# A change to a kernel

A Trainium2 kernel in raw Bass. Each change is traced through the code before it is run; then its result is given, and at the end why.

## The inputs

The reference program's inputs, by name, type and shape:

~~~text
L0_attn_x: float32 [16, 256, 128]
L0_attn_W_theta: float32 [32, 128]
L0_attn_W_phi: float32 [32, 128]
L0_attn_W_g: float32 [128, 128]
L0_ffn_w1_w: float32 [512, 128]
L0_ffn_w1_s: float32 [512]
L0_ffn_w2_w: float32 [512, 128]
L0_ffn_w2_s: float32 [512]
L0_ffn_h1_w: float32 [512, 512]
L0_ffn_h1_s: float32 [512]
L0_ffn_h2_w: float32 [512, 512]
L0_ffn_h2_s: float32 [512]
L0_ffn_w3_w: float32 [128, 512]
L0_ffn_w3_s: float32 [128]
L1_attn_W_Q: float32 [128, 128]
L1_attn_W_K: float32 [128, 128]
L1_attn_W_V: float32 [128, 128]
L1_attn_W_O: float32 [128, 128]
L1_ffn_Wr: float32 [8, 128]
L1_ffn_A: float32 [8, 64, 128]
L1_ffn_Bw: float32 [8, 128, 64]
~~~

## The kernel

This version passes the check below. Parts that the changes do not touch are left out, as marked.

~~~python
from contextlib import ExitStack
from dataclasses import dataclass, field
import numpy as np
import concourse.bass as bass
from concourse import mybir
F32 = mybir.dt.float32
F32R = mybir.dt.float32r
BF16 = mybir.dt.bfloat16
ALU = mybir.AluOpType
ACT = mybir.ActivationFunctionType
AX = mybir.AxisListType.X
NB = 16
S = 256
D = 128
HID = 512
NC = 8
TC = 512
NH = 16
DHEAD = 8
EPS = 1e-5
NEG = -1.0e30
SCALE = float(1.0 / np.sqrt(np.float32(DHEAD)))
PARTS = [(0, 1024), (1024, 3072), (3072, 5632)]
# ... lines 24 to 44 left out
TAKES = {
    "weights": [("V", 2.0, 2.1)], "scan": [("A", 1.9, 2.0)], "second_parts": [("V", 0.6, 0.6)],
    "flag": [("P", 0.1, 0.2), ("V", 0.1, 0.15)], "mark": [("P", 0.1, 0.1)],
    "stat": [("V", 1.39, 1.48)], "power": [("G", 1.02, 1.03)], "scaled": [("V", 0.07, 0.15)],
    "norm": [("V", 0.51, 0.6), ("G", 1.54, 1.57)], "norm_a": [("A", 1.54, 1.65)],
    "xtf": [("P", 0.36, 0.6), ("A", 0.48, 0.59), ("V", 0.6, 0.69)], "xta": [("P", 0.36, 0.6), ("A", 0.48, 0.59)],
    "xtp": [("P", 0.36, 0.6), ("A", 0.48, 0.59)],
    "up": [("P", 0.92, 1.07)], "silu": [("A", 0.57, 0.68)], "mul": [("V", 0.66, 0.75)],
    "split": [("A", 0.49, 0.6), ("V", 0.6, 0.69)], "hid": [("P", 0.92, 1.07)], "gelu": [("A", 0.69, 0.66)],
    "down": [("P", 0.92, 1.07)], "y": [("A", 0.57, 0.67)], "back": [("P", 0.37, 0.6), ("V", 0.6, 0.68)],
    "theta": [("P", 0.98, 1.05), ("A", 0.48, 0.57)], "phi": [("P", 0.44, 0.71), ("A", 0.32, 0.43)],
    "pg": [("P", 0.99, 1.06), ("A", 0.26, 0.36)], "att0": [("P", 1.08, 1.15), ("V", 0.6, 0.68)],
    "table": [("P", 1.1, 1.3), ("V", 0.6, 0.68)], "logit": [("P", 0.37, 0.55), ("V", 0.85, 0.95)],
    "tanh": [("A", 0.09, 0.2)], "gate": [("V", 0.14, 0.23)], "pick": [("G", 2.75, 2.82)], "pick_b": [("G", 1.25, 1.3)],
    "expert": [("P", 0.42, 0.6), ("V", 0.33, 0.41)],
    "qk": [("P", 0.95, 1.02), ("V", 1.9, 2.05)], "turned": [("G", 1.23, 1.27)],
    "cast0": [("A", 0.52, 0.62), ("S", 0.95, 0.95), ("D", 2.5)], "rest0": [("G", 1.11, 1.16)],
    "cast1": [("A", 0.52, 0.62), ("S", 0.95, 0.95), ("D", 2.5)],
    "rest1": [("G", 1.12, 1.16), ("S", 0.95, 0.95), ("D", 2.3)], "reloc": [("S", 2.95, 2.95), ("D", 3.6)],
    "value": [("P", 0.83, 1.05), ("A", 0.48, 0.59)], "vexp": [("A", 0.31, 0.41)], "ones": [("G", 2.64, 2.7)],
    "pass1": [("P", 0.35, 0.51), ("V", 0.868, 0.95)], "peak": [("V", 0.88, 1.0)],
    "max_out": [("P", 0.22, 0.29), ("V", 0.2, 0.27), ("S", 1.18, 1.18), ("D", 3.2)],
    "pass2": [("P", 0.34, 0.5), ("A", 0.69, 0.81)],
    "weigh": [("P", 0.79, 0.86), ("A", 0.27, 0.38)], "ot_out": [("S", 0.45, 0.45), ("D", 6.6)],
    "vl_in": [("S", 1.12, 1.12), ("D", 3.7)], "recip": [("V", 1.66, 1.74)], "norm_out": [("G", 0.68, 0.72)],
    "proj": [("P", 0.64, 0.71), ("V", 0.33, 0.41)], "store": [("S", 0.9, 0.9)], "sel": [("S", 0.5, 0.5)],
    "spread": [("P", 3.6, 3.8), ("V", 2.15, 2.3)],
}
HOPS = {"P": 0.06, "V": 0.04, "A": 0.04, "G": 0.08, "S": 0.05}
BESIDE = ("norm",)
KINDS = {"up": "r", "hid": "r", "down": "r", "pass1": "h", "pass2": "h"}
TABLES = {"silu": "silu", "gelu": "gelu", "pass2": "exp"}
AHEAD = 0.0
KEPT = 4
QUEUED = 1.5
LEAD = 14
FILLED = 0.65
QUEUE = [(0, 0), (0, 1), (0, 2)] + [(p, c - 3 * p) for c in range(3, NC) for p in (0, 1)] + [(1, 5), (1, 6), (1, 7)]
class Ring:
    def __init__(self, ids):
        self.ids, self.i = list(ids), -1
        self.free = {k: [] for k in self.ids}
    def get(self, order):
        while True:
            for k in range(len(self.ids)):
                i = self.ids[(self.i + 1 + k) % len(self.ids)]
                free = self.free[i]
                if free is not None and order.left(free) <= order.clock["P"] + AHEAD:
                    self.i = self.ids.index(i)
                    self.free[i] = None
                    return i, free
            yield
class Order:
# ... lines 98 to 128 left out
    def put(self, name, **k):
        n = self.count.get(name, 0)
        self.count[name] = n + 1
        st = Step(name, n, **k)
        self.steps.append(st)
        src = list(st.src) if isinstance(st.src, (list, tuple)) else [st.src]
        if name in ("hid", "down"):
            src = src[st.x:st.x + 2]
        ready = max([s.at["A"] if s.name in ("cast0", "cast1") else s.done for s in src if s is not None]
                    + [self.left(st.emptied)])
        later = self.left(st.emptied2)
        t = ready
        for i, (eng, us, *way) in enumerate(TAKES[name]):
            if eng == "D":
                t += us
                continue
            if eng == "P":
                kind = KINDS.get(name, "f")
                self.clock["P"] += 0.08 * (kind != "h" and self.pe == "h")
                self.pe = kind
            if eng == "A":
                table = "gelu" if name == "tanh" and self.table == "silu" else TABLES.get(name, self.table)
                self.clock["A"] += 1.29 * (table != self.table)
                self.table = table
            if i or name == "up":
                t = max(t, later - 0.45 * (name == "up"))
            s0 = max((ready if name in BESIDE else t) + HOPS[eng], self.clock[eng])
            if eng == "P":
                self.fill(s0)
                self.idle_from = s0 + us
            self.note(eng, s0, s0 + us, name)
            self.clock[eng] = s0 + us
            t = st.at[eng] = s0 + way[0]
        st.done = max([t] + [st.at[e] for e in st.at if name in BESIDE])
        return st
    def fill(self, t):
        free = {b: f for b, f in [*enumerate(self.bank), *self.sr.free.items()] if f}
        if not free or not self.count.get("mark"):
            return
        b = min(free, key=lambda b: self.left(free[b]))
        n = int((t - max(self.idle_from, self.left(free[b]) + 0.06) - 0.15) * FILLED / 0.06)
        if n > 1:
            self.note("P", max(self.idle_from, self.left(free[b]) + 0.06), max(self.idle_from, self.left(free[b]) + 0.06) + 0.06 * n, "keep")
            k = self.count.get("keep", 0)
            self.count["keep"] = k + 1
            self.steps.insert(-1, Step("keep", k, x=n, b=b, emptied=free[b]))
    def note(self, eng, a, z, name):
        pass
    def left(self, steps):
        return max([s.at["A"] if s.name == "pass2" else s.at["V"] - 0.25 if s.name == "logit" else s.done
                    for s in steps or []] + [0.0])
    def add(self, prio, job):
        self.jobs.append((prio, len(self.steps), job))
    def run(self):
        while self.jobs:
            n = len(self.steps)
            self.jobs.sort(key=lambda j: (j[0]() if callable(j[0]) else j[0], j[1]))
            for j in list(self.jobs):
                if next(j[2], "end") == "end":
                    self.jobs.remove(j)
                if len(self.steps) > n:
                    break
            else:
                self.clock["P"] += 0.1
                assert self.clock["P"] < 1e4, "no job can go on"
    def until(self, t):
        while self.clock["P"] + AHEAD < t:
            yield
    def single(self):
        while True:
            ok = [b for b in range(6) if self.bank[b] is not None and self.left(self.bank[b]) <= self.clock["P"] + AHEAD]
            if ok:
                b = min(ok, key=lambda b: self.left(self.bank[b]))
                free, self.bank[b] = self.bank[b], None
                return b, free
            yield
    def pair(self, eng):
        while True:
            for b in (4, 2, 0):
                if self.clock[eng] < self.clock["P"] + QUEUED and self.bank[b] is not None and self.bank[b + 1] is not None and self.left(self.bank[b] + self.bank[b + 1]) <= self.clock["P"] + AHEAD:
                    return b
            yield
    def layer_norm(self, kind, c, src):
        i, free = yield from self.lnr.get(self)
        st = self.put("stat", kind=kind, c=c, i=i, emptied=free, src=src)
        yield from self.until(st.done - 0.5)
        st = self.put("power", kind=kind, c=c, i=i, src=st)
        yield from self.until(st.done - 0.3)
        if kind == "n":
            st = self.put("scaled", c=c, i=i, src=st)
        nm = self.put("norm_a" if kind == "n" else "norm", kind=kind, c=c, i=i, src=st)
        yield from self.until(nm.done)
        return i, nm
    def feed(self, s, box):
        p, c = box["ffn"]
        while p and c not in self.l0_done:
            yield
        i, nm = yield from self.layer_norm("f", c, None)
        b, free = yield from self.sr.get(self)
        xt = self.put("xtf", c=c, s=s, i=i, b=b, emptied=free, src=nm)
        self.lnr.free[i] = [xt]
        self.sr.free[b] = [xt]
        box["xt"] = xt
    def next_feed(self, s):
        if not self.queue:
            return None
        box = {"ffn": self.queue.pop(0)}
        self.add(1, self.feed(s, box))
        return box
# ... lines 238 to 302 left out
    def ending(self, p, c, b, mm):
        _, free = yield from self.yr.get(self)
        y = self.put("y", c=c, b=b, src=mm, emptied=free)
        self.bank[b] = [y]
        yield from self.until(y.done)
        b, free = yield from self.sr.get(self)
        bk = self.put("back", c=c, b=b, emptied=free, src=y)
        self.sr.free[b] = [bk]
        self.yr.free[0] = [bk]
        self.add(2, self.first_moe(c, bk) if p else self.attn0(c, bk))
    def normed_T(self, kind, c, src):
        yield from self.until(src.done - 0.5)
        i, nm = yield from self.layer_norm(kind, c, src)
        x, xfree = yield from self.xtr.get(self)
        b, free = yield from self.sr.get(self)
        xt = self.put("xta", c=c, i=i, x=x, b=b, emptied=free, emptied2=xfree, src=nm)
        self.lnr.free[i] = [xt]
        self.sr.free[b] = [xt]
        yield from self.until(xt.done)
        return x, xt
# ... lines 323 to 366 left out
    def first_moe(self, c, src):
        o = yield from self.moe(c, src, "m")
        yield from self.prepare(c, o)
# ... lines 370 to 403 left out
    def opening(self):
        for n in range(KEPT):
            m = 1 if n < 3 else 2
            while len(self.dead) < m:
                yield
            yield from self.until(self.dead[m - 1].done)
            self.qfree[n] = self.vfree[n] = [self.put("ones", i=n, x=m, src=self.dead[m - 1])]
        self.put("sel")
    def attend(self, u, prep, va):
        while self.turn["reloc"] != u or self.qfree[u % KEPT] is None:
# ... lines 414 to 424 left out
    def lead(self):
        return 5.5 if self.count.get("pass1", 0) < self.count.get("pass2", 0) + LEAD else 6.5
    def peaks(self, u, rl):
        while self.turn["peaks"] != u:
            yield
        yield from self.until(rl.done)
        for i in range(8):
            k = yield from self.pair("V")
            p1 = self.put("pass1", u=u, g=i, src=rl, b=k, emptied=self.bank[k] + self.bank[k + 1])
            self.bank[k] = self.bank[k + 1] = [p1]
            yield
        self.turn["peaks"] += 1
        self.add(3.5, self.maxima(u, p1))
    def maxima(self, u, p1):
        yield from self.until(p1.done - 0.3)
        pk = self.put("peak", u=u, src=p1, emptied=self.hmfree)
        yield from self.until(pk.done)
        b, free = yield from self.sr.get(self)
        mx = self.put("max_out", u=u, b=b, emptied=free, src=pk)
        self.hmfree = [mx]
        self.sr.free[b] = [mx]
        yield from self.until(mx.done)
        self.add(6, self.probs(u, mx))
# ... lines 448 to 465 left out
        self.qfree[u % KEPT] = [p2]
        self.turn["probs"] += 1
        for g in (2, 3):
            yield from self.until(ps[2 * g + 1].done)
            yield from self.weigh(u, g)
        self.vfree[u % KEPT] = [self.last_weigh]
        self.add(5, self.fin(u, self.last_weigh))
    def weigh(self, u, g):
        b, free = yield from self.sr.get(self)
        w = self.put("weigh", u=u, g=g, b=b, emptied=free, emptied2=self.otfree[u % 2])
        self.sr.free[b] = [w]
        self.pbfree[2 * g % 4] = self.pbfree[2 * g % 4 + 1] = [w]
        self.last_weigh = w
    def fin(self, u, w):
        yield from self.until(w.done)
        if u < NB - 1:
            o = self.put("ot_out", u=u, c=u // 2, src=w)
            self.otfree[u % 2] = [o]
        while self.vcfree[u % 2] is None:
            yield
        if u < NB - 1:
            yield from self.until(o.done - 0.5)
            ld = self.put("vl_in", u=u, src=o, emptied=self.vcfree[u % 2])
            self.vcfree[u % 2] = None
            yield from self.until(ld.done)
            rc = self.put("recip", u=u, src=ld)
            on = self.put("norm_out", u=u, src=rc)
        else:
            b, free = yield from self.sr.get(self)
            on = self.put("spread", u=u, b=b, src=w, emptied=free, emptied2=self.vcfree[u % 2])
            self.sr.free[b] = [on]
        yield from self.until(on.done)
        b, free = yield from self.sr.get(self)
        o = self.put("proj", c=u // 2, u=u, b=b, emptied=free, src=on)
        self.vcfree[u % 2] = [o]
        self.sr.free[b] = [o]
        self.outs[u // 2] += 1
        if self.outs[u // 2] == 2:
            o = yield from self.moe(u // 2, o, "n")
            yield from self.until(o.done)
            self.put("store", c=u // 2)
    def lay(self):
        self.put("weights", j=0)
        self.add(3, self.stream(0))
        self.add(3, self.stream(1))
        self.add(4, self.opening())
        self.run()
class Once:
    def __init__(self, e, seen=None):
        self.e, self.seen = e, dict(seen or {})
    def wait_ge(self, sem, n):
        if n > 0 and self.seen.get(id(sem), 0) < n:
            self.e.wait_ge(sem, n)
            self.seen[id(sem)] = n
def build(nc, I, out):
    order = Order()
    with ExitStack() as ctx:
        def sb(name, shape, dt=F32):
            return ctx.enter_context(nc.sbuf_tensor(name, shape, dt))
        def sem(name):
            return ctx.enter_context(nc.semaphore(name))
        X = sb("X", [128, 32, D])
        IDN = sb("IDN", [128, 128])
        IDB = sb("IDB", [128, 128], BF16)
        IM = sb("IM", [128, 2, 128], BF16)
        MK = sb("MK", [128, 2, 2, 128], BF16)
        ML = sb("ML", [128, 2, 2, 128], BF16)
        SC = sb("SC", [128, 17])
        TH = sb("TH", [128, 32])
        PG = sb("PG", [128, 160])
        WR = sb("WR", [128, 8])
        WQ = sb("WQ", [128, 3, 128])
        WO = sb("WO", [128, 128])
        COS = sb("COS", [128, S])
        SIN = sb("SIN", [128, S])
        MHALF = sb("MHALF", [128, 4])
        ST = sb("ST", [128, 3, 4, 6])
        MV = sb("MV", [128, 3, 4, 2])
        VE = sb("VE", [128, 3, 4])
        RS = sb("RS", [128, 3, 4])
        NR = sb("NR", [128, 3, 4])
        XN = sb("XN", [128, 3, 4, 128])
        XT = sb("XT", [128, 2, TC])
        TOP = sb("TOP", [128, 2, 2, 8])
        WHO = sb("WHO", [128, 2, 2, 8], mybir.dt.uint32)
        BOTH = sb("BOTH", [1, 2, 2, 2], mybir.dt.uint32)
        DF = sb("DF", [128, 2, 2])
        TT = sb("TT", [128, 2, 2])
        GS = sb("GS", [128, 2, 2, 2])
        PT = sb("PT", [128, 8, 128])
        WT = sb("WT", [128, 2, 128])
        WB = sb("WB", [128, 2, 2, 128])
        FL = sb("FL", [128, 3])
        FS = sb("FS", [128, 4])
        FI = sb("FI", [1, 1], mybir.dt.int32)
        Y = sb("Y", [128, TC])
        THT = sb("THT", [32, TC])
        PH = sb("PH", [128, 4, 160])
        MM = sb("MM", [32, 2, 128])
        XP = sb("XP", [128, 2, TC])
        AE = XT[:, 0, :].rearrange("p (k d) -> p k d", k=4)
        BT = XT[:, 1, :].rearrange("p (k d) -> p k d", k=4)
        MASKS = XP[:, :, :].rearrange("p a (k d) -> p (a k) d", k=4)[:, 0:6, :]
        RA = sb("RA", [128, 2, TC])
        MX = sb("MX", [128, 2, 3, NH])
        HM = sb("HM", [128, 2, 2, NH], BF16)
        MT = sb("MT", [32, 2, S], BF16)
        def staged(stack, name, shape, dt=F32):
            return stack.enter_context(nc.sbuf_tensor(name, shape, dt))
# ... lines 575 to 577 left out
        VS = sb("VS", [128, 32, 128])
        CB = sb("CB", [128, 2, 3, TC], BF16)
        first = ExitStack()
        XH, XL, PH_, PL_ = {}, {}, {}, {}
        for s in (order.first, 1 - order.first):
            XH[s] = staged(first, f"XH{s}", [128, TC], F32R)
            XL[s] = staged(first, f"XL{s}", [128, TC], F32R)
            for k in "ab":
                PH_[s, k] = staged(first, f"{k}h{s}", [128, 4 * TC], F32R)
                PL_[s, k] = staged(first, f"{k}l{s}", [128, 4 * TC], F32R)
        G = staged(first, "G", [128, 3, TC])
        WH = staged(first, "WH", [128, 5632], F32R)
        WL = staged(first, "WL", [128, 5632], F32R)
        first.close()
        QS, KS, VA = {}, {}, {}
        for n in range(KEPT):
            QS[n] = sb(f"QS{n}", [128, 8, S], BF16)
            KS[n] = sb(f"KS{n}", [128, 8, S], BF16)
            VA[n] = sb(f"VA{n}", [128, 2, NH, 32])
        PB = sb("PB", [128, 4, 3, 2, 128])
        OT = [sb(f"OT{n}", [128, 4, S]) for n in range(2)]
        VC = sb("VC", [128, 2, S])
        LC = sb("LC", [128, 2, S])
        SEL = sb("SEL", [128, 8, 128])
        PSA = ctx.enter_context(nc.psum_tensor("PSA", [128, 8, 512], F32))
        DQ = nc.dram_tensor("dq", [NB, 6, 2, 8, 8, S], BF16)
        DKK = nc.dram_tensor("dk", [NB, 6, 2, 8, 8, S], BF16)
        DO = nc.dram_tensor("do", [NB, 4, 32, 4, S], F32)
        s_w = [sem(f"s_w{i}") for i in range(5)]
        s_x = [sem(f"s_x{i}") for i in range(NC)]
        s_dk = [[sem(f"s_dq{c}"), sem(f"s_dk{c}")] for c in range(2)]
        s_qs = [sem(f"s_qs{u}") for u in range(KEPT)]
        s_m = [sem(f"s_m{u}") for u in range(KEPT)]
        s_dv = [sem(f"s_dv{u}") for u in range(2)]
        s_vl = [sem(f"s_vl{u}") for u in range(2)]
        s_out, s_sel, p_spread, v_on = sem("s_out"), sem("s_sel"), sem("p_spread"), sem("v_on")
        p_xtf, p_up, p_hid, p_down, p_back = (sem(n) for n in ("p_xtf", "p_up", "p_hid", "p_down", "p_back"))
        p_xta, p_theta, p_phi, p_pg, p_att0 = (sem(n) for n in ("p_xta", "p_theta", "p_phi", "p_pg", "p_att0"))
        p_logit, p_table, p_expert, p_xtp, p_qk = (sem(n) for n in ("p_logit", "p_table", "p_expert", "p_xtp", "p_qk"))
        p_value, p_max, p_pass1, p_pass2, p_weigh = (
            sem(n) for n in ("p_value", "p_max", "p_pass1", "p_pass2", "p_weigh"))
        p_proj, p_flag = sem("p_proj"), sem("p_flag")
        a_xh, a_silu, a_gelu, a_hi, a_y, a_wh = (sem(n) for n in ("a_xh", "a_silu", "a_gelu", "a_hi", "a_y", "a_wh"))
        a_xn, a_xt, a_theta, a_phi, a_pg, a_tanh = (
            sem(n) for n in ("a_xn", "a_xt", "a_theta", "a_phi", "a_pg", "a_tanh"))
        a_xp, a_value, a_vexp, a_prob, a_ot, a_scan, a_cast = (
            sem(n) for n in ("a_xp", "a_value", "a_vexp", "a_prob", "a_ot", "a_scan", "a_cast"))
        v_stat, v_nr, v_xn, v_xl, v_h, v_lo, v_x = (
            sem(n) for n in ("v_stat", "v_nr", "v_xn", "v_xl", "v_h", "v_lo", "v_x"))
        v_wh, v_wl, v_sec, v_flag = (sem(n) for n in ("v_wh", "v_wl", "v_sec", "v_flag"))
        v_top, v_who, v_both, v_df, v_gs, v_table = (sem(n) for n in ("v_top", "v_who", "v_both", "v_df", "v_gs", "v_table"))
        v_turn, v_mx, v_peak, v_mt, v_rc = (sem(n) for n in ("v_turn", "v_mx", "v_peak", "v_mt", "v_rc"))
        g_c, g_rs, g_xn, g_ones, g_wb, g_turn, g_rest, g_on = (
            sem(n) for n in ("g_c", "g_rs", "g_xn", "g_ones", "g_wb", "g_turn", "g_rest", "g_on"))
        xin = I["x"].rearrange("b (c p) d -> p (b c) d", p=128)
        xout = out.rearrange("b (c p) d -> p (b c) d", p=128)
        n_w4 = 10 * 16
        n_dk = 6 * 16
        def bank(i):
            return PSA[:, i, :]
        def chunk(c):
            return X[:, 4 * c:4 * c + 4, :].rearrange("p a d -> p (a d)")
        def cut(t, k):
            return t[:, TC * k:TC * k + TC]
        nth_down, k = {}, 0
        for st in order.steps:
# ... lines 644 to 647 left out
        for st in order.steps:
# ... lines 649 to 652 left out
        def emptied(w, steps):
            for st in steps:
# ... lines 655 to 695 left out
                elif st.name == "spread":
                    w.wait_ge(v_on, 2)
                else:
                    assert False, st.name
        def wh_done(w, part):
            if part == 0:
                w.wait_ge(v_wh, 1)
            else:
                w.wait_ge(a_wh, part)
        def ffns_dead(w, n):
            for st in order.dead[:n]:
                w.wait_ge(p_down, nth_down[id(st)])
        def tensor(e, w, steps, lo):
            def term(o, col, hi, low, part, first, last):
                e.matmul(o, WH[:, col:col + 128], hi, start=first, stop=False)
                if lo:
                    w.wait_ge(v_wl, part + 1)
                    e.matmul(o, WL[:, col:col + 128], hi, start=False, stop=False)
                return e.matmul(o, WH[:, col:col + 128], low, start=False, stop=last)
            for st in steps:
                n, c, b, u, g = st.n, st.c, st.b, st.u, st.g
                if st.name in ("xtf", "xta", "xtp"):
                    if st.src.name == "norm_a":
                        w.wait_ge(a_xn, st.src.n + 1)
                    else:
                        w.wait_ge(v_xn, st.src.n + 1)
                        w.wait_ge(g_xn, st.src.n + 1)
# ... lines 723 to 735 left out
                elif st.name == "hid":
                    H, L = PH_[st.s, "ab"[g]], PL_[st.s, "ab"[g]]
# ... lines 738 to 745 left out
                elif st.name == "down":
                    H, L = PH_[st.s, "a"], PL_[st.s, "a"]
# ... lines 748 to 793 left out
                elif st.name == "logit":
# ... lines 795 to 797 left out
                    for h in range(2):
                        t = e.matmul(PSA[:, b, 8 * h:8 * h + 8],
                                     XT[:, st.x, 256 * h:256 * h + 1].to_broadcast([128, 128]), WR[:, :],
                                     start=True, stop=True)
                    t.then_inc(p_logit, 1)
                elif st.name == "table":
                    w.wait_ge(s_w[4], n_w4)
                    emptied(w, st.emptied)
                    for k in range(4):
                        R = slice(64 * st.x, 64 * st.x + 64)
# ... lines 808 to 828 left out
                elif st.name == "pass1":
                    K, Q = KS[u % KEPT], QS[u % KEPT]
# ... lines 831 to 850 left out
                elif st.name == "max_out":
                    w.wait_ge(v_peak, 3 * st.src.n + 3)
                    emptied(w, st.emptied)
                    T = PSA[0:32, b, 0:128].bitcast(BF16)
# ... lines 855 to 858 left out
                elif st.name == "pass2":
                    K, Q = KS[u % KEPT], QS[u % KEPT]
# ... lines 861 to 867 left out
                    for k in (1, 0):
                        for h in range(2):
                            o = PSA[:, b + h, 0:384].rearrange("p (t q) -> p t q", t=3)
                            t = e.matmul(o[:, 1, :] if k else o[:, 0::2, :],
                                         K[64 * h:64 * h + 50, g, 128 * k:128 * k + 128],
                                         Q[64 * h:64 * h + 50, g, 128 * k:256], start=False, stop=(k == 0),
                                         skip_group_check=True)
                    t.then_inc(p_pass2, 1)
                elif st.name == "weigh":
                    V = VA[u % KEPT]
# ... lines 878 to 880 left out
                    for k in range(2):
                        for v in range(4):
                            P = PB[:, (2 * g + v // 2) % 4, :, v % 2, :]
                            t = e.matmul(PSA[32 * v:32 * v + 32, b, 128 * k:256], V[:, k, 4 * g + v, :],
                                         P[:, 1, :] if k else P[:, 0::2, :], start=(k == 0), stop=(k == 1))
                    t.then_inc(p_weigh, 1)
                elif st.name == "spread":
                    w.wait_ge(a_ot, st.src.n + 1)
                    w.wait_ge(s_sel, 16)
                    emptied(w, st.emptied)
                    for k in range(2):
                        for q in range(4):
                            t = e.matmul(PSA[:, b, 256 * k:256 * k + 256], SEL[:, 4 * k + q, :], OT[u % 2][:, q, :],
                                         start=(q == 0), stop=(q == 3))
                    t.then_inc(p_spread, 1)
                elif st.name == "proj":
                    if st.src.name == "spread":
                        w.wait_ge(v_on, 2)
                    else:
                        w.wait_ge(g_on, st.src.n + 1)
                    emptied(w, st.emptied)
                    for k in range(2):
                        t = e.matmul(PSA[:, b, 128 * k:128 * k + 128], VC[:, u % 2, 128 * k:128 * k + 128], WO[:, :],
                                     start=True, stop=True)
                    t.then_inc(p_proj, 1)
        def vector(e, w):
            for st in order.steps:
# ... lines 908 to 941 left out
                elif st.name == "split":
                    dst, h = "aba"[g], (G[:, i, :] if g == 0 else bank(b))
                    w.wait_ge(a_hi, n + 1)
                    e.tensor_tensor(cut(PL_[st.s, dst], st.j), h, cut(PH_[st.s, dst], st.j),
# ... lines 946 to 980 left out
                elif st.name == "table":
                    w.wait_ge(p_table, n + 1)
                    e.tensor_tensor(PT[:, st.x::2, :], PSA[:, b, :].rearrange("p (k d) -> p k d", k=4),
                                    IDN[:, :].rearrange("p (o d) -> p o d", o=1).to_broadcast([128, 4, 128]),
                                    ALU.add).then_inc(v_table, 1)
                elif st.name == "logit":
# ... lines 987 to 1001 left out
                elif st.name == "qk":
# ... lines 1003 to 1005 left out
                    for k, T in enumerate((COS, SIN)):
                        T = T[:, :].rearrange("p (o s) -> p o s", o=1).to_broadcast([128, 2, S])
# ... lines 1008 to 1010 left out
                    e.stream_shuffle(RA[:, 1, :], RA[:, 1, :], [r ^ 8 for r in range(32)]).then_inc(v_turn, 1)
                elif st.name == "pass1":
                    w.wait_ge(p_pass1, n + 1)
                    e.tensor_reduce(MX[:, u % 2, :, :].rearrange("p t (l g) -> p l t g", l=2)[:, :, :, g],
                                    PSA[:, b:b + 2, 0:384].rearrange("p l (t k) -> p l t k", t=3), AX,
                                    ALU.max).then_inc(v_mx, 1)
                elif st.name == "peak":
                    M = MX[:, u % 2, :, :]
                    w.wait_ge(v_mx, st.src.n + 1)
                    for s in st.emptied:
                        w.wait_ge(p_max, s.n + 1)
                    e.tensor_tensor(M[:, 1, :], M[:, 1, :], M[:, 2, :], ALU.max).then_inc(v_peak, 1)
                    w.wait_ge(v_peak, 3 * n + 1)
                    e.tensor_scalar(HM[:, :, 0, :], M[:, 0:2, :], -1.0, None, ALU.mult).then_inc(v_peak, 1)
                    w.wait_ge(v_peak, 3 * n + 2)
                    e.scalar_tensor_tensor(out=HM[:, :, 1, :], in0=M[:, 0:2, :], scalar=-1.0, in1=HM[:, :, 0, :],
                                           op0=ALU.mult, op1=ALU.subtract).then_inc(v_peak, 1)
                elif st.name == "max_out":
                    w.wait_ge(p_max, n + 1)
                    if u >= 2:
                        w.wait_ge(s_m[(u - 2) % KEPT], 32 * ((u - 2) // KEPT + 1))
                    e.tensor_copy(MT[:, u % 2, :], PSA[0:32, b, 0:128].bitcast(BF16)).then_inc(v_mt, 1)
                elif st.name == "recip":
                    w.wait_ge(s_vl[u % 2], 32 * (u // 2 + 1))
                    e.reciprocal(LC[:, u % 2, :], LC[:, u % 2, :]).then_inc(v_rc, 1)
                elif st.name == "spread":
                    w.wait_ge(p_spread, 1)
                    for s in st.emptied2:
                        w.wait_ge(p_proj, s.n + 1)
                    e.reciprocal(LC[:, u % 2, :], PSA[:, b, 256:512]).then_inc(v_on, 1)
                    w.wait_ge(v_on, 1)
                    e.tensor_tensor(VC[:, u % 2, :], PSA[:, b, 0:256], LC[:, u % 2, :], ALU.mult).then_inc(v_on, 1)
        def scalar(e, w):
            for st in order.steps:
                n, c, b, i, u, g = st.n, st.c, st.b, st.i, st.u, st.g
                if st.name == "norm_a":
                    w.wait_ge(v_nr, st.src.n + 1)
                    for j in range(4):
                        t = e.activation(XN[:, i, j, :], X[:, 4 * c + j, :], ACT.Identity, bias=NR[:, i, j:j + 1],
                                         scale=RS[:, i, j:j + 1])
                    t.then_inc(a_xn, 1)
                elif st.name == "xtf":
                    w.wait_ge(p_xtf, n + 1)
                    e.activation(XH[st.s][:, :], bank(b), ACT.Copy).then_inc(a_xh, 1)
                elif st.name == "silu":
# ... lines 1056 to 1064 left out
                elif st.name == "split":
                    dst = "aba"[g]
                    if g == 0:
                        w.wait_ge(v_h, st.src.n + 1)
                    else:
                        w.wait_ge(a_gelu, st.src.n + 1)
                    e.activation(cut(PH_[st.s, dst], st.j), G[:, i, :] if g == 0 else bank(b), ACT.Copy).then_inc(a_hi, 1)
                elif st.name == "y":
                    w.wait_ge(p_down, nth_down[id(st.src)])
# ... lines 1074 to 1099 left out
                elif st.name == "pg":
                    w.wait_ge(p_pg, n + 1)
                    e.activation(MM[:, :, :].rearrange("p a d -> p (a d)"), PSA[0:32, b, 0:256], ACT.Copy,
                                 scale=float(1.0 / np.sqrt(128.0))).then_inc(a_pg, 1)
                elif st.name == "tanh":
                    w.wait_ge(v_df, st.src.n + 1)
# ... lines 1106 to 1112 left out
                elif st.name in ("cast0", "cast1"):
                    k = 2 * n + (1 if st.name == "cast0" else 2)
                    if st.name == "cast0":
                        w.wait_ge(g_turn, n + 1)
                        w.wait_ge(s_dk[(c - 1) % 2][g], n_dk * ((c + 1) // 2))
                    else:
                        w.wait_ge(g_rest, 2 * n + 1)
                    e.activation(CB[:, g, k - 2 * n - 1, :], RA[:, 0, :], ACT.Copy).then_inc(a_cast, 1)
# ... lines 1121 to 1134 left out
                elif st.name == "pass2":
                    w.wait_ge(p_pass2, n + 1)
                    ffns_dead(w, 2)
                    for s in st.emptied2:
                        w.wait_ge(p_weigh, s.n + 1)
# ... lines 1140 to 1142 left out
                elif st.name == "weigh":
                    w.wait_ge(p_weigh, n + 1)
                    ffns_dead(w, 2)
                    for s in st.emptied2:
                        w.wait_ge(s_dv[u % 2], 16 * (s.u // 2 + 1))
                    e.activation(OT[u % 2][:, g, :], PSA[:, b, 0:256], ACT.Copy).then_inc(a_ot, 1)
        def gpsimd(e, w):
            e.memset(FS[:, 3:4], 1.0).then_inc(g_c, 1)
            e.memset(MHALF[:, :], -0.5).then_inc(g_c, 1)
            for st in order.steps:
# ... lines 1153 to 1173 left out
                elif st.name == "ones":
                    ffns_dead(w, st.x)
                    e.memset(KS[i][:, :, :], 1.0)
                    e.memset(VA[i][:, :, :, :], 1.0).then_inc(g_ones, 1)
                elif st.name in ("pick", "pick_b"):
                    h = 0 if st.name == "pick" else 1
                    if h == 0:
                        w.wait_ge(v_both, st.given.n + 1)
                        w.wait_ge(v_table, 2)
                        who = nc.values_load_multi_w_load_instructions(
                            BOTH[:, i, :, :].rearrange("p h k -> p (h k)"), (mybir.EngineType.Pool,), min_val=0,
                            max_val=7)[1]
                        w.wait_ge(v_gs, st.src.n + 1)
                        w.wait_ge(g_wb, 4 * n)
                    for k, to in enumerate((WB[:, i, h, :], WT[:, h, :])):
                        t = e.tensor_tensor(to, PT[:, bass.ds(who[2 * h + k], 1), :].rearrange("p o d -> p (o d)"),
                                            GS[:, i, h, k:k + 1].to_broadcast([128, 128]), ALU.mult)
                    t.then_inc(g_wb, 1)
                    w.wait_ge(g_wb, 4 * n + 2 * h + 1)
                    e.tensor_tensor(WB[:, i, h, :], WB[:, i, h, :], WT[:, h, :], ALU.add).then_inc(g_wb, 1)
                elif st.name == "turned":
                    w.wait_ge(v_turn, 3 * n + 3)
                    e.tensor_tensor(RA[:, 0, :], RA[:, 0, :], RA[:, 1, :], ALU.add).then_inc(g_turn, 1)
                elif st.name == "rest0":
                    w.wait_ge(a_cast, 2 * n + 1)
                    e.tensor_tensor(RA[:, 0, :], RA[:, 0, :], CB[:, g, 0, :], ALU.subtract).then_inc(g_rest, 1)
                elif st.name == "rest1":
                    w.wait_ge(a_cast, 2 * n + 2)
                    e.tensor_tensor(CB[:, g, 2, :], RA[:, 0, :], CB[:, g, 1, :], ALU.subtract).then_inc(g_rest, 1)
                elif st.name == "norm_out":
                    w.wait_ge(v_rc, st.src.n + 1)
                    e.tensor_tensor(VC[:, u % 2, :], VC[:, u % 2, :], LC[:, u % 2, :], ALU.mult).then_inc(g_on, 1)
        def sync(e, w):
            e.dma_start(X[:, 0:4, :], xin[:, 0:4, :]).then_inc(s_x[0], 16)
            e.dma_start(IDN[:, :], I["ident"]).then_inc(s_w[0], 16)
            e.dma_start(W5[:, 0:1024], I["w5"][:, 0:1024]).then_inc(s_w[1], 16)
            e.dma_start(SC[:, :], I["sc"]).then_inc(s_w[0], 16)
            e.dma_start(W5[:, 1024:3072], I["w5"][:, 1024:3072]).then_inc(s_w[2], 16)
            e.dma_start(X[:, 4:8, :], xin[:, 4:8, :]).then_inc(s_x[1], 16)
            e.dma_start(W5[:, 3072:5632], I["w5"][:, 3072:5632]).then_inc(s_w[3], 16)
            for c in range(2, NC):
                e.dma_start(X[:, 4 * c:4 * c + 4, :], xin[:, 4 * c:4 * c + 4, :]).then_inc(s_x[c], 16)
            for dst, src in ((MASKS, "masks"), (TH[:, :], "th"), (PG[:, :], "pg"), (WR[:, :], "wr"),
                             (AE, "ae"), (BT, "bt"), (WQ[:, :, :], "wq"), (WO[:, :], "wo"),):
                e.dma_start(dst, I[src]).then_inc(s_w[4], 16)
            for T, src in ((COS, "cos"), (SIN, "sin")):
                e.dma_start(T[:, :], I[src]).then_inc(s_w[4], 16)
            places = ((slice(0, 3), slice(3, 6, 2), slice(4, 5)), (slice(2, 5), slice(0, 6, 5), slice(1, 2)))
            def spread(st, part):
                for h in range(2):
                    to = (DQ, DKK)[st.g][2 * st.c + h, places[st.g][part]].rearrange("t l w g s -> (l w g) t s")
                    m = to.shape[1]
                    e.dma_start(to, CB[:, st.g, part, S * h:S * h + S].rearrange("p (o s) -> p o s", o=1).to_broadcast(
                        [128, m, S])).then_inc(s_dk[st.c % 2][st.g], 16)
            for st in order.steps:
# ... lines 1229 to 1234 left out
                    spread(st, 1)
                elif st.name == "rest1":
                    w.wait_ge(g_rest, 2 * n + 2)
                    spread(st, 2)
                elif st.name == "reloc":
                    for side in range(2):
                        w.wait_ge(s_dk[c % 2][side], n_dk * (c // 2 + 1))
                    w.wait_ge(g_ones, min(u, KEPT - 1) + 1)
                    for s in st.emptied:
                        if s.name == "pass2":
                            w.wait_ge(p_pass2, s.n + 1)
                    for T, src in ((KS, DKK), (QS, DQ)):
                        for h in range(2):
                            e.dma_start(T[u % KEPT][64 * h:64 * h + 48, :, :].rearrange("p g s -> p (g s)"),
                                        src[u, :, h].rearrange("t w g s -> t w (g s)")).then_inc(s_qs[u % KEPT], 16)
                elif st.name == "max_out":
                    w.wait_ge(v_mt, n + 1)
                    for m in range(2):
                        e.dma_start(QS[u % KEPT][48 + m:113 + m:64, :, :],
                                    MT[16 * m:16 * m + 16, u % 2, :]).then_inc(s_m[u % KEPT], 16)
                elif st.name == "ot_out":
                    w.wait_ge(a_ot, st.src.n + 1)
                    e.dma_start(DO[u].rearrange("v r g t -> (v r) g t"), OT[u % 2][:, :, :]).then_inc(s_dv[u % 2], 16)
                elif st.name == "vl_in":
                    w.wait_ge(s_dv[u % 2], 16 * (u // 2 + 1))
                    for s in st.emptied:
                        w.wait_ge(p_proj, s.n + 1)
                    for T, r in ((VC, 0), (LC, 8)):
                        e.dma_start(T[:, u % 2, :], DO[u, :, r:r + 8, :, :].rearrange(
                            "v r g t -> v (r g) t")).then_inc(s_vl[u % 2], 16)
                elif st.name == "sel":
                    ffns_dead(w, 2)
                    e.dma_start(SEL[:, :, :], I["sel"]).then_inc(s_sel, 16)
                elif st.name == "store":
                    w.wait_ge(v_x, ages[id(st)])
                    e.dma_start(xout[:, 4 * c:4 * c + 4, :], X[:, 4 * c:4 * c + 4, :]).then_inc(s_out, 16)
            w.wait_ge(s_out, 16 * NC)
        block = ctx.enter_context(nc.Block())
        split = next(i for i, st in enumerate(order.steps) if st.name == "mark")
        @block.sync
        def _(e):
            sync(e, Once(e))
        @block.tensor
        def _(e):
            w = Once(e)
            tensor(e, w, order.steps[:split], True)
            w.wait_ge(v_flag, 1)
            some = e.value_load(FI[0:1, 0:1], min_val=0, max_val=128)
            with e.If(some < 1):
                tensor(e, Once(e, w.seen), order.steps[split:], False)
            with e.Else():
                tensor(e, Once(e, w.seen), order.steps[split:], True)
        @block.vector
        def _(e):
            vector(e, Once(e))
        @block.scalar
        def _(e):
            scalar(e, Once(e))
        @block.gpsimd
        def _(e):
            gpsimd(e, Once(e))
def kernel(**inputs):
    import concourse.bacc as bacc
    from concourse.bass_utils import run_bass_kernel_spmd
    w = {k: np.ascontiguousarray(v) for k, v in inputs.items()}
    T = lambda a: np.ascontiguousarray(a.T)
    def rows(a):
        return np.ascontiguousarray(a.reshape(-1, 128, a.shape[1]).transpose(1, 0, 2).reshape(128, -1))
    arrays = {"x": w["L0_attn_x"]}
    arrays["w5"] = np.concatenate([T(w["L0_ffn_w1_w"]), T(w["L0_ffn_w2_w"]), rows(T(w["L0_ffn_h1_w"])),
                                   rows(T(w["L0_ffn_h2_w"])), rows(T(w["L0_ffn_w3_w"]))], axis=1)
    arrays["sc"] = np.concatenate([w[f"L0_ffn_{n}_s"].reshape(-1, 128).T for n in ("w1", "w2", "h1", "h2", "w3")],
                                  axis=1)
    arrays["th"] = T(w["L0_attn_W_theta"])
    arrays["pg"] = np.concatenate([T(w["L0_attn_W_phi"]), T(w["L0_attn_W_g"])], axis=1)
    arrays["wr"] = T(w["L1_ffn_Wr"])
    arrays["ae"] = rows(w["L1_ffn_A"].reshape(512, 128)).reshape(128, 4, 128)
    arrays["bt"] = rows(w["L1_ffn_Bw"].transpose(0, 2, 1).reshape(512, 128)).reshape(128, 4, 128)
    order = np.arange(128).reshape(8, 2, 8).transpose(1, 2, 0).reshape(-1)
    q, k = w["L1_attn_W_Q"], w["L1_attn_W_K"]
    arrays["wq"] = np.stack([q[order].T, k[order].T, w["L1_attn_W_V"].T], axis=1)
    arrays["wo"] = w["L1_attn_W_O"].T[np.arange(128).reshape(4, 4, 8).transpose(1, 2, 0).reshape(-1)]
    f32 = np.float32
    arrays["ident"] = np.eye(128, dtype=f32)
    rows2 = np.arange(128).reshape(2, 64)
    both = lambda a: np.concatenate([a[rows2].transpose(1, 0, 2)] * 2, axis=0)
    arrays["masks"] = np.concatenate([both(np.eye(128, dtype=f32)), both(np.triu(np.full((128, 128), NEG, f32), 1)),
                                      both(np.tril(np.full((128, 128), NEG, f32), -1))], axis=1)
    v, r, q = np.meshgrid(np.arange(4), np.arange(8), np.arange(4), indexing="ij")
    sel = np.zeros((128, 8, 128), f32)
    sel[32 * v + r, q, 32 * v + 4 * r + q] = 1
    sel[32 * v + 8, 4 + q, 32 * v + 4 * r + q] = 1
    arrays["sel"] = sel
    inv = (f32(10000.0) ** (f32(-2.0) * np.arange(4, dtype=f32) / f32(8))).astype(f32)
    ang = np.arange(S, dtype=f32)[:, None] * inv
    d = order % 8
    arrays["cos"] = np.cos(ang).astype(f32)[:, d // 2].T
    arrays["sin"] = (np.sin(ang).astype(f32)[:, d // 2] * np.where(d % 2, f32(-1), f32(1))).T
    arrays = {k: np.ascontiguousarray(v) for k, v in arrays.items()}
    nc = bacc.Bacc("TRN2", target_bir_lowering=False, num_devices=1)
    I = {k: nc.dram_tensor(f"in_{k}", v.shape, mybir.dt.from_np(v.dtype), kind="ExternalInput").ap()
         for k, v in arrays.items()}
    out = nc.dram_tensor("out_0", (NB, S, D), F32, kind="ExternalOutput").ap()
    build(nc, I, out)
    r = run_bass_kernel_spmd(nc, [{f"in_{k}": v for k, v in arrays.items()}], core_ids=[0])
    return r.results[0]["out_0"]
~~~

## The check

Each version is built for the chip and then run in the instruction-level simulator with its race detector on. The run must end, and the outputs must be finite and agree with the reference within bounds. A version can fail by a data race, a semaphore race, a deadlock, NaN or inf, wrong values, a read of memory that it has not written, or a refusal by the build. The simulator fills memory that was never written with NaN and refuses most reads of bytes that still belong to an earlier tile.

## Change 1, to the kernel above

~~~diff
--- before.py
+++ after.py
@@ -66,7 +66,8 @@
     "max_out": [("P", 0.22, 0.29), ("V", 0.2, 0.27), ("S", 1.18, 1.18), ("D", 3.2)],
     "pass2": [("P", 0.34, 0.5), ("A", 0.69, 0.81)],
     "weigh": [("P", 0.79, 0.86), ("A", 0.27, 0.38)], "ot_out": [("S", 0.45, 0.45), ("D", 6.6)],
-    "vl_in": [("S", 1.12, 1.12), ("D", 3.7)], "recip": [("V", 1.66, 1.74)], "norm_out": [("G", 0.68, 0.72)],
+    "tot_in": [("S", 0.5, 0.5), ("D", 2.6)], "inverse": [("V", 0.28, 0.36)],
+    "tot_out": [("S", 0.5, 0.5), ("D", 2.6)], "vl_in": [("S", 1.12, 1.12), ("D", 3.7)], "recip": [("V", 1.66, 1.74)], "norm_out": [("G", 0.68, 0.72)],
     "proj": [("P", 0.64, 0.71), ("V", 0.33, 0.41)], "store": [("S", 0.9, 0.9)], "sel": [("S", 0.5, 0.5)],
     "spread": [("P", 3.6, 3.8), ("V", 2.15, 2.3)],
 }
@@ -485,11 +486,19 @@
             yield
         if u < NB - 1:
             yield from self.until(o.done - 0.5)
+            if u < NB - 2:
+                o = self.put("tot_in", u=u, src=o)
+                yield from self.until(o.done)
+                o = self.put("inverse", u=u, src=o)
+                yield from self.until(o.done - 0.2)
+                o = self.put("tot_out", u=u, src=o)
+                yield from self.until(o.done - 0.5)
             ld = self.put("vl_in", u=u, src=o, emptied=self.vcfree[u % 2])
             self.vcfree[u % 2] = None
             yield from self.until(ld.done)
-            rc = self.put("recip", u=u, src=ld)
-            on = self.put("norm_out", u=u, src=rc)
+            if u == NB - 2:
+                ld = self.put("recip", u=u, src=ld)
+            on = self.put("norm_out", u=u, src=ld)
         else:
             b, free = yield from self.sr.get(self)
             on = self.put("spread", u=u, b=b, src=w, emptied=free, emptied2=self.vcfree[u % 2])
@@ -598,11 +607,13 @@
         OT = [sb(f"OT{n}", [128, 4, S]) for n in range(2)]
         VC = sb("VC", [128, 2, S])
         LC = sb("LC", [128, 2, S])
+        TOT = sb("TOT", [128, 2, 32])
         SEL = sb("SEL", [128, 8, 128])
         PSA = ctx.enter_context(nc.psum_tensor("PSA", [128, 8, 512], F32))
         DQ = nc.dram_tensor("dq", [NB, 6, 2, 8, 8, S], BF16)
         DKK = nc.dram_tensor("dk", [NB, 6, 2, 8, 8, S], BF16)
-        DO = nc.dram_tensor("do", [NB, 4, 32, 4, S], F32)
+        DO = nc.dram_tensor("do", [NB, 32, 4, 4, S], F32)
+        DI = nc.dram_tensor("di", [NB, 4, 4, S], F32)
         s_w = [sem(f"s_w{i}") for i in range(5)]
         s_x = [sem(f"s_x{i}") for i in range(NC)]
         s_dk = [[sem(f"s_dq{c}"), sem(f"s_dk{c}")] for c in range(2)]
@@ -610,6 +621,9 @@
         s_m = [sem(f"s_m{u}") for u in range(KEPT)]
         s_dv = [sem(f"s_dv{u}") for u in range(2)]
         s_vl = [sem(f"s_vl{u}") for u in range(2)]
+        s_tot = [sem(f"s_tot{u}") for u in range(2)]
+        s_inv = [sem(f"s_inv{u}") for u in range(2)]
+        v_inv = sem("v_inv")
         s_out, s_sel, p_spread, v_on = sem("s_out"), sem("s_sel"), sem("p_spread"), sem("v_on")
         p_xtf, p_up, p_hid, p_down, p_back = (sem(n) for n in ("p_xtf", "p_up", "p_hid", "p_down", "p_back"))
         p_xta, p_theta, p_phi, p_pg, p_att0 = (sem(n) for n in ("p_xta", "p_theta", "p_phi", "p_pg", "p_att0"))
@@ -1030,6 +1044,9 @@
                     if u >= 2:
                         w.wait_ge(s_m[(u - 2) % KEPT], 32 * ((u - 2) // KEPT + 1))
                     e.tensor_copy(MT[:, u % 2, :], PSA[0:32, b, 0:128].bitcast(BF16)).then_inc(v_mt, 1)
+                elif st.name == "inverse":
+                    w.wait_ge(s_tot[u % 2], 16 * (u // 2 + 1))
+                    e.reciprocal(TOT[:, u % 2, :], TOT[:, u % 2, :]).then_inc(v_inv, 1)
                 elif st.name == "recip":
                     w.wait_ge(s_vl[u % 2], 32 * (u // 2 + 1))
                     e.reciprocal(LC[:, u % 2, :], LC[:, u % 2, :]).then_inc(v_rc, 1)
@@ -1201,7 +1218,10 @@
                     w.wait_ge(a_cast, 2 * n + 2)
                     e.tensor_tensor(CB[:, g, 2, :], RA[:, 0, :], CB[:, g, 1, :], ALU.subtract).then_inc(g_rest, 1)
                 elif st.name == "norm_out":
-                    w.wait_ge(v_rc, st.src.n + 1)
+                    if st.src.name == "recip":
+                        w.wait_ge(v_rc, st.src.n + 1)
+                    else:
+                        w.wait_ge(s_vl[u % 2], 32 * (u // 2 + 1))
                     e.tensor_tensor(VC[:, u % 2, :], VC[:, u % 2, :], LC[:, u % 2, :], ALU.mult).then_inc(g_on, 1)
         def sync(e, w):
             e.dma_start(X[:, 0:4, :], xin[:, 0:4, :]).then_inc(s_x[0], 16)
@@ -1254,17 +1274,28 @@
                                     MT[16 * m:16 * m + 16, u % 2, :]).then_inc(s_m[u % KEPT], 16)
                 elif st.name == "ot_out":
                     w.wait_ge(a_ot, st.src.n + 1)
-                    e.dma_start(DO[u].rearrange("v r g t -> (v r) g t"), OT[u % 2][:, :, :]).then_inc(s_dv[u % 2], 16)
+                    e.dma_start(DO[u].rearrange("r v g t -> v r (g t)"), OT[u % 2][:, :, :]).then_inc(s_dv[u % 2], 16)
+                elif st.name == "tot_in":
+                    w.wait_ge(s_dv[u % 2], 16 * (u // 2 + 1))
+                    w.wait_ge(s_inv[u % 2], 16 * (u // 2))
+                    e.dma_start(TOT[:, u % 2, :], DO[u, 8].rearrange("v g (a b) -> (v g a) b", b=32)).then_inc(
+                        s_tot[u % 2], 16)
+                elif st.name == "tot_out":
+                    w.wait_ge(v_inv, st.src.n + 1)
+                    e.dma_start(DI[u].rearrange("v g (a b) -> (v g a) b", b=32), TOT[:, u % 2, :]).then_inc(
+                        s_inv[u % 2], 16)
                 elif st.name == "vl_in":
                     w.wait_ge(s_dv[u % 2], 16 * (u // 2 + 1))
                     for s in st.emptied:
                         w.wait_ge(p_proj, s.n + 1)
-                    for T, r in ((VC, 0), (LC, 8)):
-                        e.dma_start(T[:, u % 2, :], DO[u, :, r:r + 8, :, :].rearrange(
-                            "v r g t -> v (r g) t")).then_inc(s_vl[u % 2], 16)
-                elif st.name == "sel":
-                    ffns_dead(w, 2)
-                    e.dma_start(SEL[:, :, :], I["sel"]).then_inc(s_sel, 16)
+                    e.dma_start(VC[:, u % 2, :], DO[u, 0:8].rearrange("r v g t -> (r v g) t")).then_inc(
+                        s_vl[u % 2], 16)
+                    if st.src.name == "tot_out":
+                        w.wait_ge(s_inv[u % 2], 16 * (u // 2 + 1))
+                        totals = DI[u:u + 1].rearrange("o v g t -> o (v g) t").to_broadcast([8, 16, S])
+                    else:
+                        totals = DO[u, 8:16].rearrange("r v g t -> r (v g) t")
+                    e.dma_start(LC[:, u % 2, :], totals).then_inc(s_vl[u % 2], 16)
                 elif st.name == "store":
                     w.wait_ge(v_x, ages[id(st)])
                     e.dma_start(xout[:, 4 * c:4 * c + 4, :], X[:, 4 * c:4 * c + 4, :]).then_inc(s_out, 16)
@@ -1313,7 +1344,7 @@
     order = np.arange(128).reshape(8, 2, 8).transpose(1, 2, 0).reshape(-1)
     q, k = w["L1_attn_W_Q"], w["L1_attn_W_K"]
     arrays["wq"] = np.stack([q[order].T, k[order].T, w["L1_attn_W_V"].T], axis=1)
-    arrays["wo"] = w["L1_attn_W_O"].T[np.arange(128).reshape(4, 4, 8).transpose(1, 2, 0).reshape(-1)]
+    arrays["wo"] = w["L1_attn_W_O"].T[np.arange(128).reshape(4, 4, 8).transpose(2, 1, 0).reshape(-1)]
     f32 = np.float32
     arrays["ident"] = np.eye(128, dtype=f32)
     rows2 = np.arange(128).reshape(2, 64)
@@ -1322,8 +1353,8 @@
                                       both(np.tril(np.full((128, 128), NEG, f32), -1))], axis=1)
     v, r, q = np.meshgrid(np.arange(4), np.arange(8), np.arange(4), indexing="ij")
     sel = np.zeros((128, 8, 128), f32)
-    sel[32 * v + r, q, 32 * v + 4 * r + q] = 1
-    sel[32 * v + 8, 4 + q, 32 * v + 4 * r + q] = 1
+    sel[32 * v + r, q, 16 * r + 4 * v + q] = 1
+    sel[32 * v + 8, 4 + q, 16 * r + 4 * v + q] = 1
     arrays["sel"] = sel
     inv = (f32(10000.0) ** (f32(-2.0) * np.arange(4, dtype=f32) / f32(8))).astype(f32)
     ang = np.arange(S, dtype=f32)[:, None] * inv
~~~

### Trace

1. The hunks in order.
 - `TAKES`: new `tot_in`, `inverse` and `tot_out`.
 - `fin`: units 0 to 13 gain those three steps, unit 14 keeps `recip`, and unit 15 keeps `spread`.
 - Allocation: `TOT` [128,2,32] F32 goes in before `SEL`, `DO` becomes [NB,32,4,4,S], and `DI` is new.
 - Semaphores: `s_tot[2]`, `s_inv[2]`, `v_inv`.
 - Vector: an `inverse` branch.
 - Gpsimd: `norm_out` waits on `v_rc` or on `s_vl`.
 - Sync: `ot_out` is laid out anew, `tot_in` and `tot_out` are new, `vl_in` is rewritten, and the branch for `sel` is taken out.
 - Host: `wo` rows and `sel` entries are permuted.

2. Layout of `DO`. The write is `DO[u].rearrange("r v g t -> v r (g t)")` from `OT[u % 2][:, :, :]`. OT partition is 32v+r, and its free part is (g,t), 1024 elements. The destination walks v, then r, then 1024 elements, so element (r,v,g,t) gets OT[32v+r, g, t]. The count is 4*32*1024 = 128*4*256 = 131072. The shapes differ in grouping only, as [4,32,256] against [128,256] did in the removed `vl_in`.

3. Reads back. `DO[u, 0:8]` as `(r v g) t` gives 8*4*4 = 128 rows, so VC partition is 16r+4v+g. Does `wo` agree? The old transpose (1,2,0) on a (4,4,8) array gave order (v,r,g), so the axes are (g,v,r). The new (2,1,0) gives (r,v,g), row 16r+4v+g. `sel` writes column 16r+4v+q, with q indexing OT's free group. All three agree.

4. Totals. `DO[u, 8]` as `(v g a) b` with b=32 is 4*4*8 = 128 rows of 32, which fits `TOT[:, u % 2, :]`. `DI[u]` uses the same split on the way out. `DI[u:u+1]` as [1,16,256], broadcast to [8,16,S], fills LC partition 16r+4v+g with 1/total(v,g). For unit 14, `DO[u, 8:16]` supplies rows 8 to 15 of each v. VA is 32 wide and set to 1.0 by `ones`; the copy that writes the values (`vexp`) is left out, but the earlier `vl_in` also read rows 8 to 15 as totals. The values line up.

5. Semaphore trips. For u=0: `tot_in` waits `s_dv[0]` ≥ 16 and `s_inv[0]` ≥ 0. `inverse` waits `s_tot[0]` ≥ 16, `tot_out` waits `v_inv` ≥ 1, and `vl_in` waits `s_inv[0]` ≥ 16. For u=6: `s_dv[0]` ≥ 64, `s_inv[0]` ≥ 48 from units 0, 2, 4, `s_tot[0]` ≥ 64, then `s_inv[0]` ≥ 64. For u=13: `s_inv[1]` ≥ 96 from six earlier units, then ≥ 112. For u=14 no `s_inv` is asked for, `s_dv[0]` ≥ 128 has eight posts, and `v_rc` ≥ 1 matches the only `recip`.

6. Can two DMAs in flight fill one count? The Trainium skill, under "Why a DMA increments its semaphore by 16 and not by 1", warns that two transfers in flight on one semaphore can meet a wait early. For `s_inv[u%2]`, the next `tot_out` of that parity follows `tot_in`, which waited for 16*(u//2). For `s_tot`, the `tot_in` of u+2 waits for `s_inv` of u, whose `tot_out` waited for `inverse`, which waited for `s_tot`. For `s_vl`, two posts of 16 are waited for as a full 32*(u//2+1), and the `vl_in` of u+2 waits for `p_proj` of u, behind `norm_out`. For `s_dv`, the `weigh` copy of u+2 waits for 16*(s.u//2+1) before it rewrites OT. No early pass appears.

7. Reuse of `TOT`, VC and LC. `tot_in` of u+2 rewrites a TOT half only after `tot_out` of u has landed, by the `s_inv` wait. `inverse` reads and writes the same region in one instruction, elementwise. `norm_out` on gpsimd reads VC and LC in SBUF after the full `s_vl` count, which covers both loads. LC of u+2 is written after `proj` of u, which waited `g_on`. Closed.

8. Does `TOT` land on staged feed-forward memory still in use? Taking addresses as handed out in order after `first.close()`: QS and KS 32768, VA 16384, PB 12288, OT 8192, VC 2048, LC 2048 make 73728, so TOT takes 73728 to 73984 and SEL runs to 78080. The staged buffers before `G` take 2*(4096+32768) = 73728, so both lie in `G` (73728 to 79872). The staged total, 124928, is larger, so the 256 bytes do not raise the peak. TOT's first write follows `ot_out`, which waited `a_ot`, whose producer ran `ffns_dead(w, 2)`. G's readers feed the `down` matmuls of those feeds. Closed on the printed waits.

9. Neighbours on sync. `tot_out` blocks the queue until vector has run `inverse`. Does `inverse` need a later sync instruction? It needs `s_tot` only, from the earlier `tot_in`, and all engines walk one `order.steps`, where each source precedes its user. No cycle there.

10. The removed block held `ffns_dead(w, 2)` and `e.dma_start(SEL[:, :, :], I["sel"]).then_inc(s_sel, 16)`. Who else writes SEL or posts `s_sel`? `opening` still has `self.put("sel")`, and `arrays["sel"]` is still made and even permuted. The initial sync loads cover masks, th, pg, wr, ae, bt, wq, wo, cos and sin, not sel. The diff adds no other SEL transfer. The lines left out in sync are untouched, and the passing code already held the one load in the branch now gone.

11. Who waits? In `tensor`, `spread` does `w.wait_ge(s_sel, 16)`. `Once` skips only when n ≤ 0 or the value was already seen, and this is its only printed wait. `fin` puts `spread` for u = 15 on every schedule, in both If and Else branches. `s_sel` stays 0, so TensorE stops there. `p_spread` never reaches 1, vector stops at `w.wait_ge(p_spread, 1)`, and `v_on` never reaches 2. The last `proj` is not issued, the last chunk is not stored, and sync's `w.wait_ge(s_out, 16 * NC)` wants 128 with at most 112 posted.

12. Would the read of unwritten SEL come first? The wait stands before the matmuls that read SEL, so they never issue. Work before unit 15 uses the new paths, which steps 2 to 9 found ordered. Left-out lines (`emptied`, `__init__`) are not relied on.

13. Weighing: the inverse-total path is consistent in layout, counts and reuse. The lost SEL load is certain on every schedule: a wait for 16 on a semaphore nothing increments. The forecast is a hang at unit 15's `spread`, found by the build or by the simulator.

Verdict before the run: it deadlocks (chance of passing: 3 in 100).

### Result

The version deadlocked.

~~~text
DeadlockException: Deadlock detected!
simulate(): machine quiescent with 49 timeline(s) still parked — deadlock:
  core 0 I-15740: parked on SemWait { wait: SyncWait { sync_type: semaphore, id: 136, ant_name: Some("p_spread"), wait_mode: sem_ge_imm, wait_value: Some(1), wait_reg: None }, receive_overhead_ns: 7 }
  core 0 I-17474: parked on SemWait { wait: SyncWait { sync_type: semaphore, id: 180, ant_name: Some("v_nr"), wait_mode: sem_ge_imm, wait_value: Some(7), wait_reg: None }, receive_overhead_ns: 8 }
  core 0 I-18863: parked on SemWait { wait: SyncWait { sync_type: semaphore, id: 200, ant_name: Some("v_rc"), wait_mode: sem_ge_imm, wait_value: Some(1), wait_reg: None }, receive_overhead_ns: 35 }
[cut]
~~~

## Trying a fix

Step 11 found this fault. `I-15740` is parked on `p_spread` for 1, the `spread` wait it names; behind it, `I-18863` on `v_rc` for 1 matches unit 14's `norm_out`. `I-17474`, parked on `v_nr` for 7, is printed too; the rest is cut. The repair must restore sync's `sel` branch, guard included.

~~~diff
--- before.py
+++ after.py
@@ -1297,4 +1297,7 @@
                         totals = DO[u, 8:16].rearrange("r v g t -> r (v g) t")
                     e.dma_start(LC[:, u % 2, :], totals).then_inc(s_vl[u % 2], 16)
+                elif st.name == "sel":
+                    ffns_dead(w, 2)
+                    e.dma_start(SEL[:, :, :], I["sel"]).then_inc(s_sel, 16)
                 elif st.name == "store":
                     w.wait_ge(v_x, ages[id(st)])
~~~

The load posts the 16 on `s_sel` that `spread` awaits, and `ffns_dead(w, 2)` keeps it behind the feeds whose `G` shares the shifted `SEL` bytes. It waits on no step of the new path, so no cycle appears. What the hang hid is unit 15's output and the value comparison; the permuted `sel` columns agree with the `wo` rows, 16r+4v+g, so only a slip in left-out lines remains as a risk. Chance of passing: 93 in 100.

The patched version passed the check.

The run confirms that the load was all the check missed: the restored lines post the 16 that `spread` awaits, and the values agree; the patched version was not run on a chip. The patch cures the fault and gives up nothing of the change. The hang hid more than the try says: by the parked `v_rc` and `v_nr` waits, unit 14's `norm_out` and a `norm_a` had not run either. The word "must" was too strict: the load could also stand elsewhere on sync behind `ffns_dead(w, 2)`, as long as its place closes no cycle of waits.

## Why change 1 failed

A wait for 16 on a semaphore that nothing increments never passes; the rule comes from the code. Before the change, the `sel` branch protected these lines: one load behind `ffns_dead(w, 2)`, with the increment that releases `spread`. A chip would hang too (not run). The Trainium skill, in its page on debugging hangs, names unsatisfiable semaphore waits as a usual cause.

The trace in hindsight. The forecast was right and reached the real cause. Steps 10 and 11 decided it. Recounted, these hold: 73728 bytes before `TOT`, 124928 staged, and `s_inv[1]` at 96 then 112 for unit 13. The bound of at most 112 on `s_out` holds too; the parked `v_nr` wait suggests that the real count was lower.

Step 10 leaned on left-out `sync` lines, but soundly, since the diff does not touch them. Step 8 calls its reuse closed on the printed waits, but the lines that fill `order.dead` are left out, so it rested on more than the printed code. Step 4 left the `vexp` copy unseen. The patched version keeps the new totals path, and its pass settles in the simulator the doubts of steps 2 to 9 on layout, counts and reuse. Step 13 left open whether the build or the simulator would find the hang; it was the simulator.

To carry over. When a diff removes or replaces lines, list every DMA and increment in the removed lines, and check that each semaphore still waited on can reach the counts its waits ask for.
